# Phase A self-attention: score summation redistributed between TensorE and VectorE, with a new Pool/VectorE head split and later output-quantisation steps

A Trainium2 kernel in raw Bass, reviewed for correctness before it was run.

## The reference

~~~python
import numpy as np
import jax
import jax.numpy as jnp
def _softmax(x, axis=-1):
    return jax.nn.softmax(x, axis=axis)
def _gelu(x):
    return jax.nn.gelu(x, approximate=True)
def _silu(x):
    return jax.nn.silu(x)
def _sigmoid(x):
    return jax.nn.sigmoid(x)
def _layernorm(x, axis=-1, eps=1e-05):
    m = jnp.mean(x, axis=axis, keepdims=True)
    v = jnp.var(x, axis=axis, keepdims=True)
    return (x - m) / jnp.sqrt(v + eps)
def _scatter_add(tgt, idx, src, axis=0):
    return tgt.at[idx].add(src)
def _segment_sum(src, seg, n):
    return jax.ops.segment_sum(src, seg, n)
kernel_name = 'mk_decoder_postln_d1_seqx_r8_6ca796'
def setup_inputs(seed: int=0):
    np.random.seed(seed)
    _w = jnp.asarray
    def _rec_inputs():
        import jax
        import jax.numpy as jnp
        _rk = jax.random.key(seed)
        x = 0.0003765 + 1 * jax.random.normal(jax.random.fold_in(_rk, 1), (32, 128, 128), jnp.float32)
        _lenS = 128 - jax.random.randint(jax.random.fold_in(_rk, 7), (32,), 0, max(1, 128 // 4) + 1, jnp.int32)
        _lenS2 = 128 - jax.random.randint(jax.random.fold_in(_rk, 8), (32,), 0, max(1, 128 // 4) + 1, jnp.int32)
        _ctx_1024P = jax.random.normal(jax.random.fold_in(_rk, 11), (32, 16, 128), jnp.float32)
        _ctx_1024c = jax.random.dirichlet(jax.random.fold_in(_rk, 511), 0.3 * jnp.ones((16,), jnp.float32), (32, 128))
        _ctx_1024t = jnp.einsum('bsk,bkd->bsd', _ctx_1024c, _ctx_1024P)
        _ctx_1024t = _ctx_1024t * jax.lax.rsqrt(jnp.mean(jnp.square(_ctx_1024t)) + 1e-12) * 0.953939
        ctx_1024 = -0.000292821 + 1.00034 * (_ctx_1024t + 0.3 * jax.random.normal(jax.random.fold_in(_rk, 611), (32, 128, 128), jnp.float32))
        _validS = jnp.arange(128)[None, :] < _lenS[:, None]
        _validS2 = jnp.arange(128)[None, :] < _lenS2[:, None]
        _causal = jnp.tril(jnp.ones((128, 128), dtype=bool))
        mask_BxS2_bf0 = jnp.logical_not(jnp.ones((32, 128), dtype=bool))
        return (x, ctx_1024, mask_BxS2_bf0)
    x, ctx_1024, mask_BxS2_bf0 = _rec_inputs()
    def _L0_attn_setup():
        import jax, jax.numpy as jnp
        import numpy as np
        EPS = 1e-05
        N_HEADS = 16
        def _rmsnorm(x):
            return x * jax.lax.rsqrt(jnp.mean(x * x, axis=-1, keepdims=True) + 1e-06)
        def _act_quant(x):
            s = 127.0 / jnp.clip(jnp.max(jnp.abs(x), axis=-1, keepdims=True), EPS)
            xq = jnp.clip(jnp.round(x * s), -128, 127) / s
            return x + jax.lax.stop_gradient(xq - x)
        def _weight_quant(w):
            s = 1.0 / jnp.clip(jnp.mean(jnp.abs(w)), EPS)
            wq = jnp.clip(jnp.round(w * s), -1, 1) / s
            return w + jax.lax.stop_gradient(wq - w)
        def bitlinear(x, w):
            xq = _act_quant(_rmsnorm(x))
            wq = _weight_quant(w)
            return jnp.einsum('bsd,ed->bse', xq, wq)
        key = jax.random.key(seed)
        kx, kq, kk, kv, ko = jax.random.split(key, 5)
        B, S, D = (2, 512, 128)
        return {'x': jax.random.normal(kx, (B, S, D), dtype=jnp.float32), 'wq': jax.random.normal(kq, (D, D), dtype=jnp.float32) * 0.02, 'wk': jax.random.normal(kk, (D, D), dtype=jnp.float32) * 0.02, 'wv': jax.random.normal(kv, (D, D), dtype=jnp.float32) * 0.02, 'wo': jax.random.normal(ko, (D, D), dtype=jnp.float32) * 0.02}
    _L0_attn_all = _L0_attn_setup()
    _L0_attn_in = {k: v for k, v in _L0_attn_all.items() if k in ('wq', 'wk', 'wv', 'wo')}
    del _L0_attn_all
    def _L0_xattn_setup():
        import jax, jax.numpy as jnp
        import numpy as np
        NUM_HEADS = 16
        key = jax.random.key(seed)
        ks = jax.random.split(key, 8)
        B, S, D = (2, 256, 128)
        scale = 1.0 / np.sqrt(D)
        return {'v': jax.random.normal(ks[0], (B, S, D), jnp.float32), 'k': jax.random.normal(ks[1], (B, S, D), jnp.float32), 'q': jax.random.normal(ks[2], (B, S, D), jnp.float32), 'mask': jnp.zeros((B, S), dtype=bool), 'Wq': jax.random.normal(ks[3], (D, D), jnp.float32) * scale, 'bq': jnp.zeros((D,), jnp.float32), 'Wk': jax.random.normal(ks[4], (D, D), jnp.float32) * scale, 'bk': jnp.zeros((D,), jnp.float32), 'Wv': jax.random.normal(ks[5], (D, D), jnp.float32) * scale, 'bv': jnp.zeros((D,), jnp.float32)}
    _L0_xattn_all = _L0_xattn_setup()
    _L0_xattn_in = {k: v for k, v in _L0_xattn_all.items() if k in ('Wq', 'bq', 'Wk', 'bk', 'Wv', 'bv')}
    del _L0_xattn_all
    def _L0_ffn_setup():
        import jax, jax.numpy as jnp
        import numpy as np
        B, S, D, F, E = (2, 256, 128, 512, 8)
        LN_EPS = 1e-05
        def _layer_norm(x, gamma, beta):
            mu = jnp.mean(x, axis=-1, keepdims=True)
            var = jnp.mean(jnp.square(x - mu), axis=-1, keepdims=True)
            return (x - mu) * jax.lax.rsqrt(var + LN_EPS) * gamma + beta
        key = jax.random.key(seed)
        ks = jax.random.split(key, 8)
        def xavier(k, shape):
            fan_in, fan_out = (shape[-1], shape[-2])
            a = jnp.sqrt(6.0 / (fan_in + fan_out))
            return jax.random.uniform(k, shape, jnp.float32, -a, a)
        return {'tgt': jax.random.normal(ks[0], (B, S, D), jnp.float32), 'Wr': xavier(ks[1], (E, D)), 'br': jnp.zeros((E,), jnp.float32), 'W1': xavier(ks[2], (E, F, D)), 'b1': jnp.zeros((E, F), jnp.float32), 'W2': xavier(ks[3], (E, D, F)), 'b2': jnp.zeros((E, D), jnp.float32), 'gamma': jnp.ones((D,), jnp.float32), 'beta': jnp.zeros((D,), jnp.float32)}
    _L0_ffn_all = _L0_ffn_setup()
    _L0_ffn_in = {k: v for k, v in _L0_ffn_all.items() if k in ('Wr', 'br', 'W1', 'b1', 'W2', 'b2', 'gamma', 'beta')}
    del _L0_ffn_all
    return {'x': x, 'ctx_1024': ctx_1024, 'mask_BxS2_bf0': mask_BxS2_bf0, 'L0_attn_wq': _L0_attn_in['wq'], 'L0_attn_wk': _L0_attn_in['wk'], 'L0_attn_wv': _L0_attn_in['wv'], 'L0_attn_wo': _L0_attn_in['wo'], 'L0_xattn_Wq': _L0_xattn_in['Wq'], 'L0_xattn_bq': _L0_xattn_in['bq'], 'L0_xattn_Wk': _L0_xattn_in['Wk'], 'L0_xattn_bk': _L0_xattn_in['bk'], 'L0_xattn_Wv': _L0_xattn_in['Wv'], 'L0_xattn_bv': _L0_xattn_in['bv'], 'L0_ffn_Wr': _L0_ffn_in['Wr'], 'L0_ffn_br': _L0_ffn_in['br'], 'L0_ffn_W1': _L0_ffn_in['W1'], 'L0_ffn_b1': _L0_ffn_in['b1'], 'L0_ffn_W2': _L0_ffn_in['W2'], 'L0_ffn_b2': _L0_ffn_in['b2'], 'L0_ffn_gamma': _L0_ffn_in['gamma'], 'L0_ffn_beta': _L0_ffn_in['beta']}
def reference(x, ctx_1024, mask_BxS2_bf0, L0_attn_wq, L0_attn_wk, L0_attn_wv, L0_attn_wo, L0_xattn_Wq, L0_xattn_bq, L0_xattn_Wk, L0_xattn_bk, L0_xattn_Wv, L0_xattn_bv, L0_ffn_Wr, L0_ffn_br, L0_ffn_W1, L0_ffn_b1, L0_ffn_W2, L0_ffn_b2, L0_ffn_gamma, L0_ffn_beta):
    import jax
    import jax.numpy as jnp
    def _L0_attn_ref(x, wq, wk, wv, wo):
        import jax, jax.numpy as jnp
        import numpy as np
        EPS = 1e-05
        N_HEADS = 16
        def _rmsnorm(x):
            return x * jax.lax.rsqrt(jnp.mean(x * x, axis=-1, keepdims=True) + 1e-06)
        def _act_quant(x):
            s = 127.0 / jnp.clip(jnp.max(jnp.abs(x), axis=-1, keepdims=True), EPS)
            xq = jnp.clip(jnp.round(x * s), -128, 127) / s
            return x + jax.lax.stop_gradient(xq - x)
        def _weight_quant(w):
            s = 1.0 / jnp.clip(jnp.mean(jnp.abs(w)), EPS)
            wq = jnp.clip(jnp.round(w * s), -1, 1) / s
            return w + jax.lax.stop_gradient(wq - w)
        def bitlinear(x, w):
            xq = _act_quant(_rmsnorm(x))
            wq = _weight_quant(w)
            return jnp.einsum('bsd,ed->bse', xq, wq)
        B, S, D = x.shape
        H = N_HEADS
        Dh = D // H
        q = bitlinear(x, wq).reshape(B, S, H, Dh)
        k = bitlinear(x, wk).reshape(B, S, H, Dh)
        v = bitlinear(x, wv).reshape(B, S, H, Dh)
        scores = jnp.einsum('bshd,bstd->bsht', q, k) / Dh ** 0.5
        attn = jax.nn.softmax(scores, axis=-1)
        ctx = jnp.einsum('bsht,bstd->bshd', attn, v)
        ctx = jnp.swapaxes(ctx, 1, 2).reshape(B, S, D)
        return bitlinear(ctx, wo)
    def _L0_xattn_ref(v, k, q, mask, Wq, bq, Wk, bk, Wv, bv):
        import jax, jax.numpy as jnp
        import numpy as np
        NUM_HEADS = 16
        B, Sq, D = q.shape
        H = NUM_HEADS
        hd = D // H
        def proj(x, W, b):
            y = jnp.einsum('bsd,ed->bse', x, W) + b
            return y.reshape(B, -1, H, hd).transpose(0, 2, 1, 3)
        qh = proj(q, Wq, bq)
        kh = proj(k, Wk, bk)
        vh = proj(v, Wv, bv)
        scores = jnp.einsum('bhqd,bhkd->bhqk', qh, kh) / jnp.sqrt(jnp.asarray(hd, jnp.float32))
        m = mask[:, None, None, :]
        scores = jnp.where(m, -jnp.inf, scores)
        w = jax.nn.softmax(scores, axis=-1)
        w = jnp.where(m, 0.0, w)
        out = jnp.einsum('bhqk,bhkd->bhqd', w, vh)
        return out.transpose(0, 2, 1, 3).reshape(B, Sq, D)
    def _L0_ffn_ref(tgt, Wr, br, W1, b1, W2, b2, gamma, beta):
        import jax, jax.numpy as jnp
        import numpy as np
        B, S, D, F, E = (2, 256, 128, 512, 8)
        LN_EPS = 1e-05
        def _layer_norm(x, gamma, beta):
            mu = jnp.mean(x, axis=-1, keepdims=True)
            var = jnp.mean(jnp.square(x - mu), axis=-1, keepdims=True)
            return (x - mu) * jax.lax.rsqrt(var + LN_EPS) * gamma + beta
        logits = jnp.einsum('bsd,ed->bse', tgt, Wr) + br
        top_v, top_i = jax.lax.top_k(logits, 2)
        top_w = jax.nn.softmax(top_v, axis=-1)
        n_exp = logits.shape[-1]
        router_w = jnp.sum(jax.nn.one_hot(top_i, n_exp, dtype=top_w.dtype) * top_w[..., None], axis=-2)
        h = jnp.einsum('bsd,efd->bsef', tgt, W1) + b1
        h = jax.nn.relu(h)
        o = jnp.einsum('bsef,edf->bsed', h, W2) + b2
        tgt2 = jnp.einsum('bsed,bse->bsd', o, router_w)
        return _layer_norm(tgt + tgt2, gamma, beta)
    x = _layernorm(x + _L0_attn_ref(x, L0_attn_wq, L0_attn_wk, L0_attn_wv, L0_attn_wo), axis=-1)
    x = _layernorm(x + _L0_xattn_ref(ctx_1024, ctx_1024, x, mask_BxS2_bf0, L0_xattn_Wq, L0_xattn_bq, L0_xattn_Wk, L0_xattn_bk, L0_xattn_Wv, L0_xattn_bv), axis=-1)
    x = _layernorm(x + _L0_ffn_ref(x, L0_ffn_Wr, L0_ffn_br, L0_ffn_W1, L0_ffn_b1, L0_ffn_W2, L0_ffn_b2, L0_ffn_gamma, L0_ffn_beta), axis=-1)
    return x
_drawn_inputs = setup_inputs
def setup_inputs(seed=0):
    import zlib
    import numpy as np
    out = dict(_drawn_inputs(seed))
    spreads = {'L0_xattn_bq': (0.0, 0.271),
     'L0_xattn_bk': (0.0, 2.0),
     'L0_xattn_bv': (0.0, 0.1),
     'L0_ffn_br': (0.0, 0.1),
     'L0_ffn_b1': (0.0, 0.1),
     'L0_ffn_b2': (0.0, 0.1),
     'L0_ffn_gamma': (1.0, 0.2),
     'L0_ffn_beta': (0.0, 0.1)}
    factors = {'L0_attn_wq': 6.594, 'L0_attn_wk': 7.563}
    for name, (base, spread) in spreads.items():
        noise = np.random.default_rng([zlib.crc32(name.encode()), seed]).standard_normal(out[name].shape)
        drawn = base * np.exp(spread * noise) if base else spread * noise
        out[name] = jnp.asarray(drawn.astype(out[name].dtype))
    for name, factor in factors.items():
        out[name] = (out[name] * factor).astype(out[name].dtype)
    return out
~~~

## The kernel before

This version passed the check below.

Parts that the change does not touch are left out, as marked.

~~~python
from contextlib import ExitStack
import concourse.bass as bass
from concourse import mybir
def decoder_layer(nc, x, ctx_1024, mask, wq, wk, wv, wo, Wq, bq, Wk, bk, Wv, bv,
                  Wr, br, W1, b1, W2, b2, gamma, beta, out):
    F32, BF16, F16 = mybir.dt.float32, mybir.dt.bfloat16, mybir.dt.float16
    U8, U32, I32 = mybir.dt.uint8, mybir.dt.uint32, mybir.dt.int32
    ALU, ACT, AX = mybir.AluOpType, mybir.ActivationFunctionType, mybir.AxisListType
    B, P, D = x.shape
    H, HD = 16, D // 16
    E, F = W1.shape[0], W1.shape[1]
    FC = F // P
    TB = 4
    T = B // TB
    NT = TB * P
    HS = 64
    HR = P // HS
    HG = H // HR
    X_SCALE = 8.0
    HP = 11
    NEG = -1e30
    ROUND = 1.5 * 2.0 ** 23
    A_STEPS, B_STEPS, C_STEPS = 84, 80, 96
    CREDIT = 16
    ctx = ExitStack()
    with ctx:
        def sb(name, shape, dt=F32):
            return ctx.enter_context(nc.sbuf_tensor(name, shape, dt))
        counters = []
        def sem(name):
            s = ctx.enter_context(nc.semaphore(name))
            counters.append(s)
            return s
        def after(eng, s, n):
            eng.wait_ge(s, n + CREDIT)
        def after_dma(eng, s, n):
            eng.wait_ge(s, 16 * (n + CREDIT))
        class Chain:
# ... lines 39 to 45 left out
        X = sb("X", [P, B, D])
        Y = sb("Y", [P, B, D])
# ... lines 48 to 55 left out
        W_T = sb("W_T", [P, 3, D])
# ... lines 57 to 75 left out
        b2_parts = sb("b2_parts", [3 * E, 3, D], BF16)
        ident = sb("ident", [P, P])
        ident16 = sb("ident16", [P, P], BF16)
        ones = sb("ones", [P, P])
# ... lines 80 to 88 left out
        PS = ctx.enter_context(nc.psum_tensor("PS", [P, 8, 512], F32))
        x_sq = ctx.enter_context(nc.semaphore("x_sq"))
        x_ms = ctx.enter_context(nc.semaphore("x_ms"))
        x_rms = ctx.enter_context(nc.semaphore("x_rms"))
        x_scaled = ctx.enter_context(nc.semaphore("x_scaled"))
        w1_in = ctx.enter_context(nc.semaphore("w1_in"))
        w_int_ready = ctx.enter_context(nc.semaphore("w_int_ready"))
        w_ready = ctx.enter_context(nc.semaphore("w_ready"))
        w_scaled = ctx.enter_context(nc.semaphore("w_scaled"))
        w_top_ready = ctx.enter_context(nc.semaphore("w_top_ready"))
        small_psum = ctx.enter_context(nc.semaphore("small_psum"))
        small_ready = ctx.enter_context(nc.semaphore("small_ready"))
        wT_psum = ctx.enter_context(nc.semaphore("wT_psum"))
        w_high = ctx.enter_context(nc.semaphore("w_high"))
        x0_in = ctx.enter_context(nc.semaphore("x0_in"))
        x_in = ctx.enter_context(nc.semaphore("x_in"))
        w_in = ctx.enter_context(nc.semaphore("w_in"))
        xw_in = ctx.enter_context(nc.semaphore("xw_in"))
        ffn_in = ctx.enter_context(nc.semaphore("ffn_in"))
        out_done = ctx.enter_context(nc.semaphore("out_done"))
        consts = ctx.enter_context(nc.semaphore("consts"))
        prep_pe = ctx.enter_context(nc.semaphore("prep_pe"))
        prep_dve = ctx.enter_context(nc.semaphore("prep_dve"))
        prep_act = ctx.enter_context(nc.semaphore("prep_act"))
        prep_pool = ctx.enter_context(nc.semaphore("prep_pool"))
        w_abs_ready = ctx.enter_context(nc.semaphore("w_abs_ready"))
        w_split = ctx.enter_context(nc.semaphore("w_split"))
        b1_psum = ctx.enter_context(nc.semaphore("b1_psum"))
        dve_chain = ctx.enter_context(nc.semaphore("dve_chain"))
        act_chain = ctx.enter_context(nc.semaphore("act_chain"))
        pool_chain = ctx.enter_context(nc.semaphore("pool_chain"))
# ... lines 120 to 123 left out
        rec1 = sb("rec1", [P, B])
        s1 = sb("s1", [P, B])
        inv1 = sb("inv1", [P, B])
        inv1sq = sb("inv1sq", [P, B])
        w_qk = sb("w_qk", [P, 1])
        c_qk = sb("c_qk", [P, B])
        c_v = sb("c_v", [P, B])
        xq_f = sb("xq_f", [P, TB, D])
        xq = sb("xq", [P, TB, D], BF16)
        xqT = sb("xqT", [P, TB, P], BF16)
        qkv = sb("qkv", [P, 4, 3 * D])
        QK = sb("QK", [P, 4, 2, H, HS], BF16)
        QKT = sb("QKT", [P, 8, HG, P], BF16)
        prod1 = QK[:].rearrange("p a b c d -> p (a b c d)").bitcast(F32).rearrange("p (a b) -> p a b", a=2)
        prod2 = QKT[:].rearrange("p a b c -> p (a b c)").bitcast(F32).rearrange("p (a b) -> p a b", a=2)
        S1 = sb("S1", [P, H * H])
        S1m = sb("S1m", [P, 2, H])
        S1d = sb("S1d", [P, 2, H * H])
        E1 = sb("E1", [P, 2, H * H])
        E1sum = sb("E1sum", [P, 2, H])
        E1inv = sb("E1inv", [P, 4, H])
        hctx = sb("hctx", [P, 2, D])
        ysq = sb("ysq", [P, TB, D])
        ssq2 = sb("ssq2", [P, TB])
        ms2 = sb("ms2", [P, TB])
        amax2 = sb("amax2", [P, TB])
        rms2 = sb("rms2", [P, TB])
        clip2 = sb("clip2", [P, TB])
        rec2 = sb("rec2", [P, TB])
        s2 = sb("s2", [P, TB])
        f2 = sb("f2", [P, TB])
        yq_f = sb("yq_f", [P, TB, D])
        yq = sb("yq", [P, TB, D], BF16)
        yqT = sb("yqT", [P, TB, P], BF16)
        z1 = sb("z1", [P, TB, D])
        bn1 = sb("bn1", [P, TB, 6])
        mv1 = sb("mv1", [P, TB, 2])
        ve1 = sb("ve1", [P, TB])
        rstd1 = sb("rstd1", [P, TB])
        shuffle = nc.dram_tensor("shuffle", [B, H, P, HD], F32, kind="Internal").ap()
        xq_ready = sem("xq_ready")
        xqT_psum = sem("xqT_psum")
        xqT_ready = sem("xqT_ready")
        qkv_psum = sem("qkv_psum")
        qkv_ready = sem("qkv_ready")
        qk_prod = sem("qk_prod")
        s1_ready = sem("s1_ready")
        e1_ready = sem("e1_ready")
        av_prod = sem("av_prod")
        qk_share = sem("qk_share")
        av_share = sem("av_share")
        s_psum = sem("s_psum")
        hctx_psum = sem("hctx_psum")
        hctx_ready = sem("hctx_ready")
        shuffled = sem("shuffled")
        y_in = sem("y_in")
        ysq_ready = sem("ysq_ready")
        ms2_ready = sem("ms2_ready")
        rms2_ready = sem("rms2_ready")
        yq_ready = sem("yq_ready")
        yqT_psum = sem("yqT_psum")
        yqT_ready = sem("yqT_ready")
        wo_psum = sem("wo_psum")
        z1_ready = sem("z1_ready")
        ve1_ready = sem("ve1_ready")
# ... lines 189 to 197 left out
        HO = 8 * (HD + 1)
        VF = 8 * (HO + HD + 1)
# ... lines 200 to 206 left out
        PT = W1_raw[:].rearrange("p (a h) q -> p a h q", a=2)
# ... lines 208 to 298 left out
        stored = sem("stored")
        def bc(ap, n):
            return ap.unsqueeze(2).broadcast_to((ap.shape[0], ap.shape[1], n))
        def batch(t, i):
# ... lines 303 to 327 left out
        def half_heads(ap, a):
            pat = "p (g r) q -> p r g q" if len(ap.shape) == 3 else "p (g r) -> p r g"
            return ap[:, 8 * a:8 * a + 8].rearrange(pat, r=HR)
        def qk_products(eng, i, first, end):
            n = end - first
            q = qkv[:, i, 0:D].rearrange("p (d h a) -> p d h a", a=1, d=HD)[:, :, first:end, :]
# ... lines 334 to 344 left out
        W_BANKS = (5, 4)
# ... lines 346 to 349 left out
        NC = E * FC
# ... lines 351 to 399 left out
        def _(pool):
# ... lines 401 to 421 left out
            ch.settle()
            pool.tensor_tensor(sel[:], bc(diag[:, 0, :], P), sel[:], ALU.mult).then_inc(consts, 1)
            pool.memset(xa[:, :, D - 1], 1.0).then_inc(consts, 1)
            pool.wait_ge(x_ms, 1)
            pool.tensor_tensor(rms1[:, 0:TB], ssq1[:, 0:TB], half[:, 0:TB], ALU.pow).then_inc(x_rms, 1)
            def a_turn(u, parity, there):
                first = isinstance(u, int) and u == 0
                for j in range(TB):
                    k = TB * u + j
                    l, i = divmod(j - 1, TB)
                    if there(-l):
                        after(pool, qkv_ready, k)
                        after(pool, s1_ready, k - 2)
                        qk_products(pool, i, 0, HP).then_inc(qk_prod, 1)
                    l, i = divmod(j - 2, TB)
                    if there(-l):
                        after(pool, e1_ready, k - 1)
                        after(pool, hctx_ready, k - 3)
                        av_products(pool, i, 0, HP).then_inc(av_prod, 1)
                    if first and j == 2:
                        pool.wait_ge(x_ms, 2)
# ... lines 443 to 466 left out
            def b_turn(u, parity, there):
# ... lines 468 to 471 left out
                for j in range(TB):
                    k = TB * u + j
                    if there(0):
# ... lines 475 to 487 left out
                        for side, low in enumerate((5, 2)):
                            last = pool.tensor_tensor(slots(j, side, low, low + 1)[:, :, 0, :], heads(qk_rest[:, side]),
                                                      slots(j, side, 1, 2)[:, :, 0, :], ALU.subtract)
                            if side == 0:
                                ch(last)
# ... lines 493 to 497 left out
            def c_turn(u, parity, there):
                for n in range(NC):
                    if n % FC == 2:
                        split_tile, e = prepared(n // FC)
                        if there(split_tile):
# ... lines 503 to 508 left out
                            pool.tensor_tensor(x_lo[:, e % 4, :], xe[:, e % 2, :], x_hi[:, e % 4, :],
                                               ALU.subtract).then_inc(xsplit_ready, 1)
                    if n == 7 and there(2):
                        after(pool, ve3_ready, u - 1)
# ... lines 513 to 519 left out
        def _(pe):
            pe.wait_ge(consts, 7)
            pe.wait_ge(prep_dve, 1)
            pe.matmul(PS[:, 0, 0:4], ones[:], w_abs[:], start=True, stop=True).then_inc(prep_pe, 1)
            pe.transpose(PS[:, 1, 0:B], mask_f[:], ident[0:B, 0:B]).then_inc(prep_pe, 1)
            pe.wait_ge(w_int_ready, 1)
            for n in range(4):
# ... lines 527 to 529 left out
            def expert(g):
                if g >= 1:
                    pe.wait_ge(w_split, g)
                for n in range(4):
                    pe.transpose(PS[:, W_BANKS[0], n * P:(n + 1) * P], W1_raw[:, 4 * g + n, :], ident[:])
                    last = pe.transpose(PS[:, W_BANKS[1], n * P:(n + 1) * P],
                                        W2_raw[:, g, n * P:(n + 1) * P], ident[:])
                last.then_inc(wT_psum, 1)
            def a_turn(u, parity, there):
                for j in range(TB):
# ... lines 540 to 543 left out
                    if there(-l):
# ... lines 545 to 547 left out
                        for t in range(H):
                            last = pe.matmul(PS[:, 6, 0:D], ident[:], prod2[:, i % 2, D * t:D * (t + 1)],
                                             start=(t == 0), stop=(t == H - 1))
                        last.then_inc(hctx_psum, 1)
                    if j == 0 and there(0):
                        after(pe, xq_ready, u + 1)
                        after(pe, xqT_ready, u)
                        for i in range(TB):
                            last = pe.transpose(PS[:, 0, i * 64:i * 64 + 64].bitcast(BF16), xq[:, i, :], ident16[:])
                        last.then_inc(xqT_psum, 1)
                        after(pe, xqT_ready, u + 1)
                    if there(0):
                        after(pe, qkv_ready, k - 1)
                        pe.matmul(PS[:, 1 + j % 2, 0:3 * D], xqT[:, j, :],
                                  w_intT[:, 0:3, :].rearrange("p a d -> p (a d)"),
                                  start=True, stop=True).then_inc(qkv_psum, 1)
                    if j == 0 and there(2):
                        after(pe, yq_ready, u - 1)
                        after(pe, yqT_ready, u - 2)
                        for i in range(TB):
                            last = pe.transpose(PS[:, 3, i * 64:i * 64 + 64].bitcast(BF16), yq[:, i, :], ident16[:])
                        last.then_inc(yqT_psum, 1)
                    if j == 1 and there(2):
                        after(pe, yqT_ready, u - 1)
                        after(pe, z1_ready, u - 2)
                        for i in range(TB):
                            last = pe.matmul(PS[:, 4, i * D:(i + 1) * D], yqT[:, i, :], w_intT[:, 3, :],
                                             start=True, stop=True)
                        last.then_inc(wo_psum, 1)
                    l, i = divmod(j - 1, TB)
                    if there(-l) and i % 2 == 0:
                        after(pe, qk_prod, k)
                        after(pe, qk_share, k)
                        after(pe, s1_ready, k - 2)
                        for d in range(HD):
                            last = pe.matmul(PS[:, 7, 0:H * H], ident[:], prod1[:, 0, H * H * d:H * H * (d + 1)],
                                             start=(d == 0), stop=(d == HD - 1))
                        last.then_inc(s_psum, 1)
                    if isinstance(u, int) and u == 0:
                        if j == 0:
                            pe.wait_ge(w1_in, 16 * 4)
                            pe.transpose(PS[:, 3, 0:E * FC], b1_rows[:], ident[0:E * FC, 0:E * FC]).then_inc(b1_psum, 1)
                        if j == 2:
                            pe.wait_ge(w_ready, 1)
                            pe.transpose(PS[:, 3, 64:64 + E], Wr_raw[:], ident[0:E, 0:E])
                            pe.wait_ge(xw_in, 16 * 8)
                            for n in range(3):
                                last = pe.transpose(PS[:, 3, (n + 1) * D:(n + 2) * D], W_raw[:, n, :], ident[:])
                            last.then_inc(small_psum, 1)
                            pe.wait_ge(ffn_in, 16 * 4)
                    for g in experts_at(u, j, 1):
# ... lines 599 to 602 left out
            def b_turn(u, parity, there):
                if there(0):
                    after(pe, x1s_ready, u + 1)
                    after(pe, qT_ready, TB * u - 1)
                    for i in range(TB):
                        last = pe.transpose(PS[:, 4, i * P:(i + 1) * P], x1s[:, i, :], ident[:])
                    last.then_inc(x1T_psum, 1)
                    after_dma(pe, ctx_in, u + 1)
                    after(pe, kT_ready, TB * u - 1)
                    for i in range(TB):
                        last = pe.transpose(PS[:, 5, i * P:(i + 1) * P], cs[:, i, :], ident[:])
                    last.then_inc(cT_psum, 1)
                def spread(bank, j, side, ready):
# ... lines 616 to 627 left out
                for j in range(TB):
# ... lines 629 to 645 left out
                    if there(-((j - 6) // TB)):
                        after(pe, outT_ready, k - 5)
                        for a in range(2):
                            last = pe.transpose(PS[:, 7, a * HO:(a + 1) * HO], outT[:, a * P:(a + 1) * P],
                                                ident[0:HO, 0:HO])
                        last.then_inc(out_psum, 1)
                    l, i = divmod(j - 3, TB)
                    if there(-l):
                        after(pe, m_ready, k - 2)
                        after(pe, qT_ready, k - 1 if there(-((j - 2) // TB)) else B)
                        after(pe, qmT_ready, k - 3)
                        spread(4, i, 0, qmT_psum)
# ... lines 658 to 690 left out
            def c_turn(u, parity, there):
# ... lines 692 to 699 left out
                for n in range(NC):
# ... lines 701 to 729 left out
                    if n == 4 and there(2):
                        after(pe, oT_ready, u - 1)
                        after(pe, rwT_ready, u if there(1) else T)
                        for i in range(TB):
                            last = pe.transpose(PS[:, 7, i * D:(i + 1) * D], oT[:, i * P:(i + 1) * P], ident[:])
                        last.then_inc(y3_psum, 1)
                    if n == 8 and there(0):
# ... lines 737 to 739 left out
                        for i in range(TB):
                            last = pe.transpose(PS[:, 7, i * P:(i + 1) * P], xa[:, i, :], ident[:])
                        last.then_inc(xaT_psum, 1)
                    if n == 11 and there(0):
# ... lines 744 to 756 left out
        def _(act):
# ... lines 758 to 775 left out
            def a_turn(u, parity, there):
                for j in range(TB):
                    k = TB * u + j
                    l, i = divmod(j - 2, TB)
                    if there(-l):
                        after(act, s1_ready, k - 1)
                        after(act, av_prod, k - 3)
                        act.activation(E1[:, i % 2, :], S1d[:, i % 2, :], ACT.Exp,
                                       scale=c_qk[:, batch(u + l, i)]).then_inc(e1_ready, 1)
                    for g in experts_at(u, j, 0):
# ... lines 786 to 790 left out
                    if there(0):
                        after(act, qkv_psum, k + 1)
                        after(act, av_prod, k - 3)
                        after(act, s1_ready, k - 2)
                        act.copy(qkv[:, j, :], PS[:, 1 + j % 2, 0:3 * D]).then_inc(qkv_ready, 1)
                    if isinstance(u, int) and u == 0 and j == 1:
                        act.wait_ge(x_in, 16)
                        x_squares(TB, B)
                    if isinstance(u, int) and u == 0 and j == 3:
                        act.wait_ge(small_psum, 1)
                        act.copy(Wr_T[:], PS[:, 3, 64:64 + E])
                        act.copy(W_T[:].rearrange("p a d -> p (a d)"), PS[:, 3, D:4 * D]).then_inc(small_ready, 1)
                        act.wait_ge(w_scaled, 1)
                    for g in experts_at(u, j, 1):
                        high_weights(g)
                    if j == 3 and there(1):
                        after_dma(act, y_in, TB * u)
                        after(act, ms2_ready, u - 1)
                        for i in range(TB):
                            last = act.activation(ysq[:, i, :], Y[:, batch(u - 1, i), :], ACT.Square,
                                                  accum_out=ssq2[:, i:i + 1])
                        last.then_inc(ysq_ready, 1)
                    if j == 0 and there(2):
                        after(act, yqT_psum, u - 1)
                        after(act, wo_psum, u - 2)
                        act.copy(yqT[:].rearrange("p a d -> p (a d)"), PS[:, 3, 0:256].bitcast(BF16)).then_inc(yqT_ready, 1)
            turns(act, 2, a_turn)
            after(act, frames_clear, 1)
            def b_turn(u, parity, there):
                if there(0):
                    after(act, x1T_psum, u + 1)
                    after(act, proj_psum, TB * u)
                    act.copy(x1T[:].rearrange("p a d -> p (a d)"), PS[:, 4, :]).then_inc(x1T_ready, 1)
                    after(act, cT_psum, u + 1)
                    act.copy(cT[:].rearrange("p a d -> p (a d)"), PS[:, 5, :]).then_inc(cT_ready, 1)
                for j in range(TB):
                    k = TB * u + j
                    if there(-((j - 6) // TB)):
# ... lines 829 to 885 left out
        def _(dve):
# ... lines 887 to 893 left out
            settle()
            dve.tensor_reduce(w_abs[:], w_raw[:], AX.X, ALU.add, apply_absolute_value=True).then_inc(prep_dve, 1)
            dve.wait_ge(x0_in, 16)
            step(dve.tensor_reduce(amax1[:, 0:TB], X[:, 0:TB, :], AX.X, ALU.max, apply_absolute_value=True))
            dve.wait_ge(x_sq, 1)
            dve.tensor_scalar(ssq1[:, 0:TB], ssq1[:, 0:TB], 1.0 / D, 1e-6, ALU.mult, ALU.add).then_inc(x_ms, 1)
            dve.wait_ge(prep_pe, 2)
            step(dve.tensor_scalar(w_mean[:], PS[:, 0, 0:4], 1.0 / (D * D), 1e-5, ALU.mult, ALU.max))
# ... lines 902 to 908 left out
            settle()
            dve.tensor_scalar(w_int[:], w_t[:], 1.0, -1.0, ALU.min, ALU.max).then_inc(w_int_ready, 1)
            step(dve.tensor_tensor(w_qk[:], w_mean[:, 0:1], w_mean[:, 1:2], ALU.mult))
            def x_scales(first, end):
# ... lines 913 to 927 left out
            def center_weights():
                dve.wait_ge(w1_in, 16 * 4)
                step(dve.tensor_tensor(W1_raw[:, :, 0:D - 1], W1_raw[:, :, 0:D - 1],
                                       W1_raw[:, :, D - 1:D].broadcast_to((P, E * FC, D - 1)), ALU.subtract))
                step(dve.tensor_scalar(Wr_raw[:, 0:D - 1], Wr_raw[:, 0:D - 1], Wr_raw[:, D - 1:D], None, ALU.subtract))
                settle()
                step(dve.tensor_copy(Wr_raw[:, D - 1:D], br_col[:]))
                dve.wait_ge(b1_psum, 1)
                dve.tensor_copy(W1_raw[:, :, D - 1], PS[:, 3, 0:E * FC]).then_inc(w_ready, 1)
            def largest_weights():
                dve.wait_ge(w_ready, 1)
                dve.wait_ge(ffn_in, 16 * 4)
                step(dve.tensor_reduce(w_top_abs[:, 0:1], W1_raw[:].rearrange("p a d -> p (a d)"), AX.X, ALU.max,
                                       apply_absolute_value=True))
                step(dve.tensor_reduce(w_top_abs[:, 1:2], W2_raw[:].rearrange("p a d -> p (a d)"), AX.X, ALU.max,
                                       apply_absolute_value=True))
                settle()
                dve.tensor_scalar(w_top_abs[:], w_top_abs[:], 1e-12, None, ALU.max).then_inc(w_abs_ready, 1)
            def weight_scales():
                dve.wait_ge(w_top_ready, 1)
# ... lines 948 to 950 left out
                for n, target in enumerate((4, 9)):
                    step(dve.tensor_scalar(scale_bits[:, n:n + 1], top_bits[:, n:n + 1], -1.0,
                                           float((254 + target) << 23), ALU.mult, ALU.add))
                settle()
                dve.tensor_scalar(b2_scale[:], w_scale[:, 0:1], w_scale[:, 1:2], X_SCALE, ALU.mult, ALU.mult
# ... lines 956 to 961 left out
                settle()
                step(dve.tensor_tensor(b2_rest[:, 0, :], b2_rep[:], b2_parts[:, 0, :], ALU.subtract))
                settle()
                step(dve.tensor_copy(b2_parts[:, 1, :], b2_rest[:, 0, :]))
                settle()
                step(dve.tensor_tensor(b2_rest[:, 1, :], b2_rest[:, 0, :], b2_parts[:, 1, :], ALU.subtract))
                settle()
                step(dve.tensor_copy(b2_parts[:, 2, :], b2_rest[:, 1, :]))
            def low_weights(g):
                dve.wait_ge(w_high, g + 1)
                for n, (hi, lo) in enumerate(((W1_hi, W1_lo), (W2_hi, W2_lo))):
                    last = dve.scalar_tensor_tensor(lo[:, FC * g:FC * g + FC, :].rearrange("p a d -> p (a d)"),
                                                    PS[:, W_BANKS[n], :], w_scale[:, n:n + 1],
                                                    hi[:, FC * g:FC * g + FC, :].rearrange("p a d -> p (a d)"),
                                                    ALU.mult, ALU.subtract)
                    if n == 0:
                        step(last)
                last.then_inc(w_split, 1)
            def norm_stats(z, bn, mv, ve, ready):
# ... lines 981 to 985 left out
                settle()
                dve.tensor_scalar(ve[:], mv[:, :, 1], 1e-5, None, ALU.add).then_inc(ready, 1)
            def norm_apply(o, z, mv, rstd):
                for i in range(TB):
                    last = dve.tensor_scalar(o(i), z[:, i, :], mv[:, i, 0:1], rstd[:, i:i + 1], ALU.subtract, ALU.mult)
                    if i < TB - 1:
                        step(last)
                return last
            def a_turn(u, parity, there):
                first = isinstance(u, int) and u == 0
                for j in range(TB):
                    k = TB * u + j
                    l2, i2 = divmod(j - 2, TB)
                    if there(-l2):
                        after(dve, e1_ready, k - 3)
                        if i2 % 2 == 0:
                            after(dve, s_psum, 2 * u + j // 2)
                            s = PS[:, 7, 0:H * H]
                        else:
                            after(dve, qk_prod, k - 1)
                            s = S1[:]
                            step(dve.tensor_reduce(s, prod1[:, 1, :].rearrange("p (d a) -> p a d", d=HD),
                                                   AX.X, ALU.add))
                            settle()
                        s = s.rearrange("p (h t) -> p h t", h=H)
                        step(dve.tensor_reduce(S1m[:, i2 % 2, :], s, AX.X, ALU.max))
                        settle()
                        dve.tensor_tensor(S1d[:, i2 % 2, :].rearrange("p (h t) -> p h t", h=H), s,
                                          bc(S1m[:, i2 % 2, :], H), ALU.subtract).then_inc(s1_ready, 1)
                    if j == 0 and there(0):
                        after(dve, xqT_psum, u)
                        for i in range(TB):
                            step(dve.tensor_scalar(xq_f[:, i, :], X[:, batch(u, i), :], rms1[:, batch(u, i)],
                                                   s1[:, batch(u, i)], ALU.mult, ALU.mult))
                        settle()
                        dve.tensor_scalar(xq[:], xq_f[:], ROUND, -ROUND, ALU.add, ALU.add).then_inc(xq_ready, 1)
                    l1, i1 = divmod(j - 1, TB)
                    if there(-l1):
                        after(dve, qkv_ready, k)
                        qk_products(dve, i1, HP, H).then_inc(qk_share, 1)
                    if there(-l2):
                        after(dve, e1_ready, k - 1)
                        av_products(dve, i2, HP, H).then_inc(av_share, 1)
                        step(dve.tensor_reduce(E1sum[:, i2 % 2, :], E1[:, i2 % 2, :].rearrange("p (h t) -> p h t", h=H),
                                               AX.X, ALU.add))
                        settle()
                        step(dve.reciprocal(E1inv[:, i2, :], E1sum[:, i2 % 2, :]))
                    for g in experts_at(u, j, 0):
                        low_weights(g)
                    l3, i3 = divmod(j - 3, TB)
                    if there(-l3):
                        after(dve, hctx_psum, k - 2)
                        after_dma(dve, shuffled, k - 4)
                        dve.scalar_tensor_tensor(hctx[:, i3 % 2, :].rearrange("p (h d) -> p h d", h=H),
                                                 PS[:, 6, 0:D].rearrange("p (h d) -> p h d", h=H),
                                                 c_v[:, batch(u + l3, i3)], bc(E1inv[:, i3, :], HD),
                                                 ALU.mult, ALU.mult).then_inc(hctx_ready, 1)
                    if first and j == 1:
                        center_weights()
                        largest_weights()
                    if first and j == 2:
                        dve.wait_ge(x_in, 16)
                        step(dve.tensor_reduce(amax1[:, TB:B], X[:, TB:B, :], AX.X, ALU.max, apply_absolute_value=True))
                        dve.wait_ge(x_sq, 2)
                        dve.tensor_scalar(ssq1[:, TB:B], ssq1[:, TB:B], 1.0 / D, 1e-6, ALU.mult, ALU.add).then_inc(x_ms, 1)
                    if first and j == 3:
                        dve.wait_ge(x_rms, 2)
                        x_scales(TB, B)
                        weight_scales()
                    for g in experts_at(u, j, 1):
                        low_weights(g)
                    if j == 3 and there(1):
                        after_dma(dve, y_in, TB * u)
                        step(dve.tensor_reduce(amax2[:], Y[:, tile(u - 1), :], AX.X, ALU.max, apply_absolute_value=True))
                        after(dve, ysq_ready, u)
                        dve.tensor_scalar(ms2[:], ssq2[:], 1.0 / D, 1e-6, ALU.mult, ALU.add).then_inc(ms2_ready, 1)
                    if j == 0 and there(2):
                        after(dve, rms2_ready, u - 1)
                        after(dve, yqT_psum, u - 2)
                        step(dve.tensor_tensor(clip2[:], amax2[:], rms2[:], ALU.mult))
                        settle()
                        step(dve.tensor_scalar(clip2[:], clip2[:], 1e-5, None, ALU.max))
                        settle()
                        step(dve.reciprocal(rec2[:], clip2[:]))
                        step(dve.tensor_scalar(f2[:], clip2[:], 1.0 / 127, w_mean[:, 3:4], ALU.mult, ALU.mult))
                        settle()
                        step(dve.tensor_scalar(s2[:], rec2[:], 127.0, None, ALU.mult))
                        settle()
                        for i in range(TB):
                            step(dve.tensor_scalar(yq_f[:, i, :], Y[:, batch(u - 2, i), :], rms2[:, i:i + 1],
                                                   s2[:, i:i + 1], ALU.mult, ALU.mult))
                        settle()
                        dve.tensor_scalar(yq[:], yq_f[:], ROUND, -ROUND, ALU.add, ALU.add).then_inc(yq_ready, 1)
                    if j == 2 and there(2):
                        after(dve, wo_psum, u - 1)
                        for i in range(TB):
                            last = dve.scalar_tensor_tensor(z1[:, i, :], PS[:, 4, i * D:(i + 1) * D], f2[:, i:i + 1],
                                                            X[:, batch(u - 2, i), :], ALU.mult, ALU.add)
                            if i < TB - 1:
                                step(last)
# ... lines 1086 to 1088 left out
                    if j == 3 and there(2):
                        after(dve, rstd1_ready, u - 1)
                        norm_apply(lambda i: X[:, batch(u - 2, i), :], z1, mv1, rstd1).then_inc(x1_ready, 1)
            turns(dve, 2, a_turn, ch, A_STEPS)
            def b_turn(u, parity, there):
                for j in range(TB):
                    k = TB * u + j
                    def half_max(a):
                        if there(-((j - 2) // TB)):
                            after(dve, score_psum, 2 * (k - 2) + a + 1)
                            dve.tensor_reduce(half_heads(m2[:], a), banks(a).rearrange("p r (g t) -> p r g t", t=P),
                                              AX.X, ALU.max).then_inc(max_done, 1)
                    half_max(0)
                    if there(0):
# ... lines 1103 to 1105 left out
                        p = PS[:, 6, 0:3 * D].rearrange("p (a d) -> p a d", a=3)
                        step(dve.tensor_tensor(Va[:, TB * parity + j], p[:, 2], b_qkv[:, 2], ALU.add))
                        dve.tensor_tensor(qk_f[:, j % 2], p[:, 0:2], b_qkv[:, 0:2], ALU.add).then_inc(qkv_copied, 1)
                    l, i = divmod(j - 6, TB)
                    if there(-l):
                        after(dve, out_psum, k - 5)
                        o = PS[:, 7, 0:H * (HD + 1)].rearrange("p (h d) -> p h d", h=H)
                        step(dve.tensor_scalar(sum2[:], o[:, :, HD], 1e-30, None, ALU.max))
                        settle()
                        step(dve.reciprocal(rsum2[:], sum2[:]))
                        settle()
                        dve.tensor_tensor(att2[:, i, :].rearrange("p (h d) -> p h d", h=H), o[:, :, 0:HD],
                                          bc(rsum2[:], HD), ALU.mult).then_inc(att_ready, 1)
                    half_max(1)
                    l, i = divmod(j - 1, TB)
# ... lines 1121 to 1126 left out
                    if there(-l):
# ... lines 1128 to 1132 left out
                        settle()
                        step(dve.tensor_tensor(m_rest[:, 0], m_neg[:], parts3[:, :, 0], ALU.subtract))
                        settle()
                        step(dve.tensor_copy(parts3[:, :, 1], m_rest[:, 0]))
                        settle()
                        dve.tensor_tensor(parts3[:, :, 2], m_rest[:, 0], parts3[:, :, 1], ALU.subtract
                                          ).then_inc(m_ready, 1)
                    if j == 1 and there(2):
# ... lines 1141 to 1151 left out
            def c_turn(u, parity, there):
                for n in range(NC):
                    if there(1):
                        after(dve, h_hi_ready, NC * (u - 1) + n + 1)
                        dve.scalar_tensor_tensor(h_lo[:, n % 4, :], PS[:, n % 4, :], 0.0, h_hi[:, n % 4, :],
                                                 ALU.max, ALU.subtract).then_inc(h_lo_ready, 1)
                    if n % FC == 1:
                        lag, e = prepared(n // FC)
# ... lines 1160 to 1168 left out
                    if n == 14 and there(0):
# ... lines 1170 to 1174 left out
                        settle()
                        dve.tensor_tensor(gap[:], top[:, :, 1], top[:, :, 0], ALU.subtract).then_inc(gap_ready, 1)
                    if n == 15 and there(0):
                        for i in range(TB):
# ... lines 1179 to 1208 left out
                    if n == 5 and there(2):
                        after(dve, y3_psum, u - 1)
                        dve.tensor_tensor(z3[:], PS[:, 7, :].rearrange("p (a d) -> p a d", a=TB), X[:, tile(u - 2), :],
                                          ALU.add).then_inc(z3_ready, 1)
                        after(dve, z3_ready, u - 1)
                        norm_stats(z3, bn3, mv3, ve3, ve3_ready)
# ... lines 1215 to 1233 left out
_INS = ["x", "ctx_1024", "mask_BxS2_bf0", "L0_attn_wq", "L0_attn_wk", "L0_attn_wv", "L0_attn_wo",
        "L0_xattn_Wq", "L0_xattn_bq", "L0_xattn_Wk", "L0_xattn_bk", "L0_xattn_Wv", "L0_xattn_bv",
        "L0_ffn_Wr", "L0_ffn_br", "L0_ffn_W1", "L0_ffn_b1", "L0_ffn_W2", "L0_ffn_b2", "L0_ffn_gamma", "L0_ffn_beta"]
def kernel(**inputs):
# ... lines 1238 to 1243 left out
    for name in _INS:
        a = _np.ascontiguousarray(inputs[name])
        arrays[f"in_{name}_dram"] = a
        args.append(nc.dram_tensor(f"in_{name}_dram", a.shape, _mybir.dt.from_np(a.dtype), kind="ExternalInput").ap())
    args.append(nc.dram_tensor("out_dram", inputs["x"].shape, _mybir.dt.float32, kind="ExternalOutput").ap())
# ... lines 1249 to 1252 left out
~~~

## The change

The change rebalances the per-token head attention. For every batch, TensorE now sums the products of heads 0–7 over the head dimension into PSUM, while VectorE reduces heads 8–15 itself; before, the two engines took alternate whole batches. Pool forms the products of 13 heads instead of 11, and TensorE's half depends on Pool alone, so the `qk_share` semaphore goes away. The quantised-output transpose, its copy and the `wo` matmul each move one step later in the turn, and `A_STEPS` follows the new number of chained VectorE instructions.

~~~diff
--- before.py
+++ after.py
@@ -16,12 +16,12 @@
     HS = 64
     HR = P // HS
     HG = H // HR
     X_SCALE = 8.0
-    HP = 11
+    HP = 13
     NEG = -1e30
     ROUND = 1.5 * 2.0 ** 23
-    A_STEPS, B_STEPS, C_STEPS = 84, 80, 96
+    A_STEPS, B_STEPS, C_STEPS = 112, 80, 96
     CREDIT = 16
     ctx = ExitStack()
     with ctx:
         def sb(name, shape, dt=F32):
@@ -135,10 +135,10 @@
         QK = sb("QK", [P, 4, 2, H, HS], BF16)
         QKT = sb("QKT", [P, 8, HG, P], BF16)
         prod1 = QK[:].rearrange("p a b c d -> p (a b c d)").bitcast(F32).rearrange("p (a b) -> p a b", a=2)
         prod2 = QKT[:].rearrange("p a b c -> p (a b c)").bitcast(F32).rearrange("p (a b) -> p a b", a=2)
-        S1 = sb("S1", [P, H * H])
-        S1m = sb("S1m", [P, 2, H])
+        S1 = sb("S1", [P, D])
+        S1m = sb("S1m", [P, H])
         S1d = sb("S1d", [P, 2, H * H])
         E1 = sb("E1", [P, 2, H * H])
         E1sum = sb("E1sum", [P, 2, H])
         E1inv = sb("E1inv", [P, 4, H])
@@ -169,9 +169,8 @@
         qk_prod = sem("qk_prod")
         s1_ready = sem("s1_ready")
         e1_ready = sem("e1_ready")
         av_prod = sem("av_prod")
-        qk_share = sem("qk_share")
         av_share = sem("av_share")
         s_psum = sem("s_psum")
         hctx_psum = sem("hctx_psum")
         hctx_ready = sem("hctx_ready")
@@ -560,28 +559,27 @@
                         after(pe, qkv_ready, k - 1)
                         pe.matmul(PS[:, 1 + j % 2, 0:3 * D], xqT[:, j, :],
                                   w_intT[:, 0:3, :].rearrange("p a d -> p (a d)"),
                                   start=True, stop=True).then_inc(qkv_psum, 1)
-                    if j == 0 and there(2):
+                    if j == 1 and there(2):
                         after(pe, yq_ready, u - 1)
                         after(pe, yqT_ready, u - 2)
                         for i in range(TB):
                             last = pe.transpose(PS[:, 3, i * 64:i * 64 + 64].bitcast(BF16), yq[:, i, :], ident16[:])
                         last.then_inc(yqT_psum, 1)
-                    if j == 1 and there(2):
+                    if j == 2 and there(2):
                         after(pe, yqT_ready, u - 1)
                         after(pe, z1_ready, u - 2)
                         for i in range(TB):
                             last = pe.matmul(PS[:, 4, i * D:(i + 1) * D], yqT[:, i, :], w_intT[:, 3, :],
                                              start=True, stop=True)
                         last.then_inc(wo_psum, 1)
                     l, i = divmod(j - 1, TB)
-                    if there(-l) and i % 2 == 0:
+                    if there(-l):
                         after(pe, qk_prod, k)
-                        after(pe, qk_share, k)
                         after(pe, s1_ready, k - 2)
                         for d in range(HD):
-                            last = pe.matmul(PS[:, 7, 0:H * H], ident[:], prod1[:, 0, H * H * d:H * H * (d + 1)],
+                            last = pe.matmul(PS[:, 7, 0:D], ident[:], prod1[:, i % 2, H * H * d:H * H * d + D],
                                              start=(d == 0), stop=(d == HD - 1))
                         last.then_inc(s_psum, 1)
                     if isinstance(u, int) and u == 0:
                         if j == 0:
@@ -809,9 +807,9 @@
                         for i in range(TB):
                             last = act.activation(ysq[:, i, :], Y[:, batch(u - 1, i), :], ACT.Square,
                                                   accum_out=ssq2[:, i:i + 1])
                         last.then_inc(ysq_ready, 1)
-                    if j == 0 and there(2):
+                    if j == 1 and there(2):
                         after(act, yqT_psum, u - 1)
                         after(act, wo_psum, u - 2)
                         act.copy(yqT[:].rearrange("p a d -> p (a d)"), PS[:, 3, 0:256].bitcast(BF16)).then_inc(yqT_ready, 1)
             turns(act, 2, a_turn)
@@ -997,22 +995,22 @@
                     k = TB * u + j
                     l2, i2 = divmod(j - 2, TB)
                     if there(-l2):
                         after(dve, e1_ready, k - 3)
-                        if i2 % 2 == 0:
-                            after(dve, s_psum, 2 * u + j // 2)
-                            s = PS[:, 7, 0:H * H]
-                        else:
-                            after(dve, qk_prod, k - 1)
-                            s = S1[:]
-                            step(dve.tensor_reduce(s, prod1[:, 1, :].rearrange("p (d a) -> p a d", d=HD),
-                                                   AX.X, ALU.add))
-                            settle()
-                        s = s.rearrange("p (h t) -> p h t", h=H)
-                        step(dve.tensor_reduce(S1m[:, i2 % 2, :], s, AX.X, ALU.max))
-                        settle()
-                        dve.tensor_tensor(S1d[:, i2 % 2, :].rearrange("p (h t) -> p h t", h=H), s,
-                                          bc(S1m[:, i2 % 2, :], H), ALU.subtract).then_inc(s1_ready, 1)
+                        after(dve, qk_prod, k - 1)
+                        own = S1[:].rearrange("p (h t) -> p h t", t=H)
+                        summed = PS[:, 7, 0:D].rearrange("p (h t) -> p h t", t=H)
+                        less = S1d[:, i2 % 2, :].rearrange("p (h t) -> p h t", h=H)
+                        step(dve.tensor_reduce(S1[:], prod1[:, i2 % 2, :].rearrange("p (d a) -> p a d", d=HD)[:, D:2 * D, :],
+                                               AX.X, ALU.add))
+                        settle()
+                        step(dve.tensor_reduce(S1m[:, H // 2:H], own, AX.X, ALU.max))
+                        after(dve, s_psum, k - 1)
+                        step(dve.tensor_reduce(S1m[:, 0:H // 2], summed, AX.X, ALU.max))
+                        settle()
+                        step(dve.tensor_tensor(less[:, H // 2:H], own, bc(S1m[:, H // 2:H], H), ALU.subtract))
+                        dve.tensor_tensor(less[:, 0:H // 2], summed, bc(S1m[:, 0:H // 2], H), ALU.subtract
+                                          ).then_inc(s1_ready, 1)
                     if j == 0 and there(0):
                         after(dve, xqT_psum, u)
                         for i in range(TB):
                             step(dve.tensor_scalar(xq_f[:, i, :], X[:, batch(u, i), :], rms1[:, batch(u, i)],
@@ -1021,9 +1019,9 @@
                         dve.tensor_scalar(xq[:], xq_f[:], ROUND, -ROUND, ALU.add, ALU.add).then_inc(xq_ready, 1)
                     l1, i1 = divmod(j - 1, TB)
                     if there(-l1):
                         after(dve, qkv_ready, k)
-                        qk_products(dve, i1, HP, H).then_inc(qk_share, 1)
+                        step(qk_products(dve, i1, HP, H))
                     if there(-l2):
                         after(dve, e1_ready, k - 1)
                         av_products(dve, i2, HP, H).then_inc(av_share, 1)
                         step(dve.tensor_reduce(E1sum[:, i2 % 2, :], E1[:, i2 % 2, :].rearrange("p (h t) -> p h t", h=H),
@@ -1058,9 +1056,9 @@
                         after_dma(dve, y_in, TB * u)
                         step(dve.tensor_reduce(amax2[:], Y[:, tile(u - 1), :], AX.X, ALU.max, apply_absolute_value=True))
                         after(dve, ysq_ready, u)
                         dve.tensor_scalar(ms2[:], ssq2[:], 1.0 / D, 1e-6, ALU.mult, ALU.add).then_inc(ms2_ready, 1)
-                    if j == 0 and there(2):
+                    if j == 1 and there(2):
                         after(dve, rms2_ready, u - 1)
                         after(dve, yqT_psum, u - 2)
                         step(dve.tensor_tensor(clip2[:], amax2[:], rms2[:], ALU.mult))
                         settle()
~~~

## The check

The check is the build for the chip, then a run in the instruction-level simulator with its race detector on. The run must end, and the outputs must be finite and agree with the reference within bounds. The ways it can end:

A. it passes
B. a data race: two accesses to the same memory (SBUF, PSUM or DRAM) that nothing orders, a PSUM bank conflict among them
C. a semaphore race: a wait that different increments can meet, or an increment or clear that is not ordered with a wait and can change what the wait sees
D. deadlock or hang: instructions wait on each other for ever, whether the build finds the cycle, the simulator stops, or the run times out
E. NaN or inf turns up in an output or on the way
F. wrong values: finite, but they differ from the reference by more than the check allows
G. a read of memory that was never written or still holds another tile's data, or an access out of bounds
H. the build refuses the kernel: no space, an operand or instruction that the hardware rules do not allow, or a check of the builder such as low-precision accumulation
I. the chip stops the program with an error

## The review, before the run

**Least trusted: PSUM bank 7, `PS[:, 7, 0:D]`.** PE writes it for batch n = k-1 at step k, and DVE reads it for batch k-2 at its own step k. The matmul used to run only under `i % 2 == 0`, so the region's previous contents belonged to batch k-3. `after(pe, s1_ready, k - 2)` means S1 of batches 0..k-3 is finished, which was exactly enough.

The guard is now `if there(-l):`, so every batch writes the same 128 columns. The previous contents belong to batch k-2, and releasing them needs `s1_ready >= k-1`. The wait is still k-2. `prod1` alternates on `i % 2`, but the PSUM target does not.

Other paths that might supply the missing order:
- `after(pe, qk_prod, k)`: Pool's product k-1 itself waits for `s1_ready` k-2. The Pool work before it is av of batch k-3, which proves only S1 of k-3.
- `after(pe, qkv_ready, k - 1)`: this reaches back further still.
- At j=0 with `there(0)`, `xq_ready` comes after DVE's S1 of the same step, so that step is ordered. At j=1 with `there(2)`, `yq_ready` does the same.
- Steps j=2 and j=3, and j=1 of the early turns, get nothing comparable. `yqT_ready` at j=2 reaches only DVE's j=1.
- The hctx matmul at the head of PE's step has its waits left out. DVE consumes hctx at j-3, and Pool finishes av of k-3 in the step before, so PE most likely uses j-3 as well. That proves S1 of k-3 only. A lag of j-2 would close the hole.

First turn with numbers:
- At k=2, PE's S(1) needs `qk_prod` 2 and `s1_ready` 0, so S1 of batch 0 is not required.
- Pool's qk(1) needs `qkv_ready` 2 and `s1_ready` 0, and it precedes av(0).
- DVE at j=1 enters `center_weights()` and `largest_weights()`. These wait for weight DMAs and run passes of about 4096 elements before DVE reaches S1(0) at j=2.
- PE's `w_ready` wait at j=2 comes after S(1), so it does not hold PE back.
- PE can therefore overwrite batch 0's sums with `start=True` before DVE reads them. `after(dve, s_psum, k - 1)` asks for 1 and still passes when the count is 2.

This is an unordered PE write against a DVE read. If they overlap in time, it is also the same-bank collision that the Trainium skill's PSUM page describes. If it went undetected, the scores would be wrong.

**Checked and found safe**
- `prod1` writes by Pool: `after(pool, s1_ready, k - 2)` covers batch k-3, the slot's last user. S1 of that batch waited for its own `s_psum`, so PE's read is covered too.
- Dropping `qk_share`: PE reads heads 0–7, all from Pool (0–12). DVE reads 8–15 after `qk_prod` k-1 plus its own 13–15.
- DVE's own products: the E1sum `settle()` orders them before the next reduce. At k=1, the `settle()` in `center_weights` does.
- `S1d`: its two halves are separate instructions and only the last signals `s1_ready`. `norm_apply` already relies on DVE completing in order.
- `A_STEPS`: a turn had 42 chained steps (84 for two). It now has 16 for S1, 4 for products and 36 others, which is 56, or 112 for two.
- `s_psum`: one increment per batch, and waiting for k-1 for batch k-2 matches.
- Moved output steps: DVE yq, PE transpose and ACT copy at j=1, then PE `wo` and DVE z1 at j=2. Each waits only on earlier work, so there is no cycle.
- Shapes: `S1` is [P,128], the reduce input is [P,128,8], and `S1m` halves of 8 broadcast over 16 keys. The matmul stays inside one bank, and each DVE op has at most one PSUM input.
- Numerics: the same fp32 sums and per-head max.

Chances: A 8%, B 82%, C 2%, D 2%, E 0.5%, F 4%, G 0.5%, H 1%, I 0%.

Forecast: B.

## The result

The version failed with a data race.

~~~text
PsumBankConflict: PSUM bank conflict (core 0): DVE READ(PS) and the earlier PE WRITE(PS) both use PSUM bank 7, partitions 0-31, and nothing orders them: the earlier instruction is PE instruction #30 and engine DVE is only synchronized with PE instructions through #21. Two engines may not access one 2048-byte PSUM bank within the same 32-partition quadrant at the same time, reads included and whether or not their bytes overlap (here partitions 0-127 on PE and 0-127 on DVE): the bank is one single-ported RAM per partition and the hardware does not arbitrate. On trn2 the NEFF runs to completion and NRT reports TRAINIUM_NC_ERROR_TYPE_PSUM_COLLISION (NRT_EXEC_COMPLETED_WITH_ERR, code 1004), a colliding read can return corrupted data and a colliding Activation or DVE write is mostly dropped; measured for every pairing of a PE write, an Activation read or write and a DVE read or write in one block, clean across quadrants and across banks. Order the two with a semaphore wait, or put them on different banks. (neuron-cc's scheduler fences such pairs, in a pass concourse does not run; Tile serializes the accesses to each PSUM bank.)
Prior Instruction I-1412 :  PE Matmult out=[dt.float32@PS_set+3584:[[4096, 128], [1, 128]]] in=[dt.float32@QK_set+3840:[[4096, 128], [1, 128]], dt.float32@ident_set:[[128, 128], [1, 128]]] start_tensor_calc=False stop_tensor_calc=True tile_size=(128, 128) tile_position=(0, 0)  update:S[s_psum]++1
Current Instruction I-6895 : DVE TensorReduce wait:S[s_psum]>=17 out=[dt.float32@S1m_set:[[16, 128], [1, 8]]] in=[dt.float32@PS_set+3584:[[4096, 128], [16, 8], [1, 16]]] op=AluOpType.max axis=AxisListType.X  update:S[dve_chain]++1
~~~

## The repair

A later version passed the same check. Against the failing version:

~~~diff
--- before.py
+++ after.py
@@ -570,19 +570,19 @@
                         after(pe, yqT_ready, u - 1)
                         after(pe, z1_ready, u - 2)
                         for i in range(TB):
                             last = pe.matmul(PS[:, 4, i * D:(i + 1) * D], yqT[:, i, :], w_intT[:, 3, :],
                                              start=True, stop=True)
                         last.then_inc(wo_psum, 1)
                     l, i = divmod(j - 1, TB)
                     if there(-l):
                         after(pe, qk_prod, k)
-                        after(pe, s1_ready, k - 2)
+                        after(pe, s1_ready, k - 1)
                         for d in range(HD):
                             last = pe.matmul(PS[:, 7, 0:D], ident[:], prod1[:, i % 2, H * H * d:H * H * d + D],
                                              start=(d == 0), stop=(d == HD - 1))
                         last.then_inc(s_psum, 1)
                     if isinstance(u, int) and u == 0:
                         if j == 0:
                             pe.wait_ge(w1_in, 16 * 4)
                             pe.transpose(PS[:, 3, 0:E * FC], b1_rows[:], ident[0:E * FC, 0:E * FC]).then_inc(b1_psum, 1)
                         if j == 2:
~~~

## Why

**The fault.** Bank 7 became a single buffer used by every batch, but the wait that guards its reuse stayed one batch short. At step k of phase A, PE sums the products of batch k-1 into `PS[:, 7, 0:D]`. At its own step k, DVE reads the sums of batch k-2 from the same 128 columns.

Before the change, PE ran this group only under `if there(-l) and i % 2 == 0:`. The previous contents of bank 7 then belonged to batch k-3. `after(pe, s1_ready, k - 2)` says that batches 0 to k-3 have passed their score step, which was exactly enough.

The change makes the guard `if there(-l):`, so the previous contents belong to batch k-2. Releasing them needs `s1_ready` at k-1, and the wait still asked for k-2. `prod1[:, i % 2, ...]` alternates between two slots. The PSUM target does not.

**How the message comes about.** The DVE instruction waits for `S[s_psum]>=17`. With `CREDIT = 16` that is `after(dve, s_psum, k - 1)` at k-1 = 1, so k = 2, and the reader is the max over batch 0's sums.

The PE instruction reads `QK_set+3840`. A slot of `prod1` holds 2048 fp32 values, and 3840 - 2048 = 1792 = 7 × 256. It is therefore the d = 7 matmul of an odd batch, with `stop_tensor_calc=True`.

The numbering fits batch 1:
- two prep instructions and four prep transposes: #1–#6 (taking one transpose per pass of `for n in range(4):`, whose body is not printed);
- j=0: four `xq` transposes, one qkv matmul and the `b1_rows` transpose: #7–#12;
- j=1: a qkv matmul #13 and the eight sums of batch 0: #14–#21;
- j=2: a qkv matmul #22 and the eight sums of batch 1: #23–#30.

DVE's wait for one `s_psum` increment synchronises it through #21, and the conflicting write is #30. PE's own wait at k = 2 was `s1_ready` 0, which says nothing about batch 0. Its `qk_prod` wait does not help either: Pool's product of batch 1 needs `s1_ready` 0 and comes before Pool's `av_products` of batch 0.

DVE is also late there. At j=1 it runs `center_weights()` and `largest_weights()` before it reaches batch 0's scores.

**The repair.** The only changed line is `after(pe, s1_ready, k - 1)`. PE now starts batch k-1 only once batch k-2 has signalled. The signalling instruction is the last DVE `tensor_tensor`, which itself reads `summed`. The `tensor_reduce` on the same columns is settled before it. Both readers are therefore finished when PE's `start=True` write begins.

This cures the reuse and does not merely silence the check. It adds no cycle: of PE's sums, DVE's score step for batch k-2 waits for none later than the group of the step before, and the repaired version passed. The price is that the two no longer overlap on this bank. Alternating the sums between two banks would need a free bank (not run).

The new `HP`, `A_STEPS` and the later `yq`/`wo` steps are untouched by the repair and did not open this hole. The removal of `qk_share`, which the repair also leaves as it is, did play a part. DVE signalled that semaphore from its own products of batch k-1, which stand after its score step for batch k-2 in the same step. `after(pe, qk_share, k)` therefore also held PE back until those reads were done; kept under the new guard it would have ordered this pair (not run).

**Not settled.** The run stopped at this race, so no output values were compared. Later steps with the same short wait were not reached.

## On a chip

Yes. The Trainium skill's PSUM page says that a TensorE write and a VectorE read of one bank and quadrant at the same time raise `PSUM_COLLISION`, that the run still completes with status 1004, and that colliding reads mostly get wrong data. By the code, even without an overlap in time, if PE finishes batch 1 before DVE's read then batch 0's heads 0–7 would use batch 1's scores; how often either happens on a chip is not run.

## The review in hindsight

The forecast, the place and the short wait were right. One entry under "Checked and found safe" was not: for "Dropping `qk_share`" the review checked which engine makes the data and missed that the wait also ordered PE after DVE's score step. The deciding step was to ask which batch last occupied `PS[:, 7, 0:D]` once `i % 2 == 0` was gone, and to compare that batch with what `s1_ready` at k-2 proves. It then looked for orderings through `qk_prod`, `qkv_ready`, `xq_ready` and `yq_ready`, and placed the first hole at k = 2 with `s_psum` asking for 1. The tool names that same pair: a wait for 17, with PE through #21 only.

It left one doubt open, the lag of the hctx matmul: "A lag of j-2 would close the hole." The printed lines did not settle this. The run does: by the count above, #22–#30 leave no room for sixteen hctx matmuls before batch 1's sums at that step.

## What to carry to other kernels

When a change makes a buffer serve every trip instead of every second one, recount each wait that releases it, because the previous occupant is now one trip nearer. Check each operand's rotation on its own: here the SBUF source had two slots and the PSUM target only one. A consumer's "at least n" wait proves that its data was produced, not that the producer has not already gone on to overwrite it. The producer must itself be ordered after the last reader. Before taking a wait out, check what else it ordered besides the data it was named for: here the dropped `qk_share` wait also kept PE behind DVE's reads.
